# A change to a kernel

A Trainium2 kernel in Tile for eight cores. Each change is traced through the code before it is run; then its result is given, and at the end why.

## The reference

~~~python
import numpy as np
import jax
import jax.numpy as jnp
def _softmax(x, axis=-1):
    return jax.nn.softmax(x, axis=axis)
def _gelu(x):
    return jax.nn.gelu(x, approximate=True)
def _silu(x):
    return jax.nn.silu(x)
def _sigmoid(x):
    return jax.nn.sigmoid(x)
def _layernorm(x, axis=-1, eps=1e-05):
    m = jnp.mean(x, axis=axis, keepdims=True)
    v = jnp.var(x, axis=axis, keepdims=True)
    return (x - m) / jnp.sqrt(v + eps)
def _scatter_add(tgt, idx, src, axis=0):
    return tgt.at[idx].add(src)
def _segment_sum(src, seg, n):
    return jax.ops.segment_sum(src, seg, n)
kernel_name = 'mk_adj_preln_d1_adj_r2_6c73da'
def setup_float32(seed: int=0):
    np.random.seed(seed)
    _w = jnp.asarray
    def _rec_inputs():
        import jax
        import jax.numpy as jnp
        _gk = jax.random.key(0)
        x = -0.0005207 + 1.001 * jax.random.normal(jax.random.fold_in(_gk, 1), (16, 512, 128), jnp.float32)
        _a = jax.random.bernoulli(jax.random.fold_in(_gk, 2), 0.03125, (16, 512, 512))
        _a = jnp.logical_or(_a, jnp.swapaxes(_a, -1, -2))
        _a = jnp.logical_or(_a, jnp.eye(512, dtype=bool))
        _af = _a.astype(jnp.float32)
        _af = _af * jax.random.uniform(jax.random.fold_in(_gk, 3), (16, 512, 512), jnp.float32, 0.05, 1)
        adj = _af
        return (x, adj)
    x, adj = _rec_inputs()
    def _L0_gnn_setup():
        import jax, jax.numpy as jnp
        import numpy as np
        B, N, F = (8, 512, 128)
        OUT, REL = (128, 16)
        NADJ = 7
        key = jax.random.key(0)
        k0, k1, k2, k3, k4 = jax.random.split(key, 5)
        features = jax.random.normal(k0, (B, N, F), dtype=jnp.float32)
        A1 = jax.random.uniform(k1, (B, N, N), dtype=jnp.float32)
        A2 = jax.random.uniform(k2, (B, N, N), dtype=jnp.float32)
        W = jax.random.normal(k3, (NADJ, F + REL, OUT), dtype=jnp.float32) * 0.05
        W_edges = jnp.ones((NADJ, REL), dtype=jnp.float32)
        b = jax.random.uniform(k4, (N, OUT), dtype=jnp.float32, minval=-0.05, maxval=0.05)
        return {'features': features, 'A1': A1, 'A2': A2, 'W': W, 'W_edges': W_edges, 'b': b}
    _L0_gnn_all = _L0_gnn_setup()
    _L0_gnn_in = {k: v for k, v in _L0_gnn_all.items() if k in ('W', 'W_edges', 'b')}
    del _L0_gnn_all
    return {'x': x, 'adj': adj, 'L0_gnn_W': _L0_gnn_in['W'], 'L0_gnn_W_edges': _L0_gnn_in['W_edges'], 'L0_gnn_b': _L0_gnn_in['b']}
def reference_float32(x, adj, L0_gnn_W, L0_gnn_W_edges, L0_gnn_b):
    import jax
    import jax.numpy as jnp
    def _L0_gnn_ref(features, A1, A2, W, W_edges, b):
        import jax, jax.numpy as jnp
        import numpy as np
        B, N, F = (8, 512, 128)
        OUT, REL = (128, 16)
        NADJ = 7
        eye = jnp.zeros_like(A1) + jnp.eye(N, dtype=A1.dtype)
        shifted = jnp.roll(eye, 1, axis=0)
        A_fwd = [A1, A2, shifted]
        A_list = A_fwd + [jnp.swapaxes(a, 1, 2) for a in A_fwd]
        A_list.append(eye)
        A = jnp.stack(A_list, axis=0)
        HW = jnp.einsum('bnf,rfo->rbno', features, W[:, :F]) + jnp.einsum('rd,rdo->ro', W_edges, W[:, F:])[:, None, None, :]
        AHW = jnp.einsum('rbnm,rbmo->rbno', A, HW)
        out = jnp.max(AHW, axis=0) + b
        return out
    h = jnp.maximum(_layernorm(x, axis=-1), 0.0)
    x = x + _L0_gnn_ref(h, adj, adj, L0_gnn_W, L0_gnn_W_edges, L0_gnn_b)
    return x
_drawn_inputs = setup_float32
def setup_float32(seed=0):
    import zlib
    import numpy as np
    out = dict(_drawn_inputs(seed))
    spreads = {'L0_gnn_W_edges': (1.0, 0.2)}
    factors = {'L0_gnn_b': 8.0}
    for name, (base, spread) in spreads.items():
        noise = np.random.default_rng([zlib.crc32(name.encode()), seed]).standard_normal(out[name].shape)
        drawn = base * np.exp(spread * noise) if base else spread * noise
        out[name] = jnp.asarray(drawn.astype(out[name].dtype))
    for name, factor in factors.items():
        out[name] = (out[name] * factor).astype(out[name].dtype)
    return out
def setup_inputs():
    return {k: jnp.asarray(v).astype(jnp.bfloat16) for k, v in setup_float32(0).items()}
def reference(**inputs):
    out = reference_float32(**{k: v.astype(jnp.float32) for k, v in inputs.items()})
    return jax.tree.map(lambda v: v.astype(jnp.bfloat16), out)
~~~

## The kernel

This version passes the check below.

~~~python
import concourse.bass as bass
from concourse import mybir
from concourse.libnrt import (
    PhysicalAddress,
    get_dma_mask_from_physical,
    logical_to_physical_core_id,
)
F32 = mybir.dt.float32
BF = mybir.dt.bfloat16
ACT = mybir.ActivationFunctionType
ALU = mybir.AluOpType
ENG = mybir.EngineType
AX = mybir.AxisListType
CORES = ("core_b", "core_a", "hbm")
SLOT = [r & 1 | (r & 4) >> 1 | (r & 2) << 1 for r in range(8)]
ADJ = (0, 1, 3, 4)
EYE = (2, 5, 6)
def input_shard_spec():
    return {"x": (CORES, None, None), "adj": (CORES, None, None)}
def kernel(tc, ins, outs):
    nc = tc.nc
    x, adj, W, We, b = (ins[k] for k in ("x", "adj", "L0_gnn_W", "L0_gnn_W_edges", "L0_gnn_b"))
    out = outs[0]
    NB, N, F, R, T = 2, 512, 128, 7, 4
    from contextlib import ExitStack
    with ExitStack() as st:
        const = st.enter_context(tc.tile_pool(name="const", bufs=1))
        big = st.enter_context(tc.tile_pool(name="big", bufs=1))
        psM = st.enter_context(tc.tile_pool(name="psM", bufs=4, space=bass.MemoryType.PSUM))
        psO = st.enter_context(tc.tile_pool(name="psO", bufs=4, space=bass.MemoryType.PSUM))
        xs = big.tile([128, NB, T, F], BF, name="xs")
        A = [big.tile([128, T, N], BF, name=f"A{i}") for i in range(NB)]
        Wm = const.tile([128, R, 128], BF, name="Wm")
        Wr = const.tile([16, R, 128], BF, name="Wr")
        WeT = const.tile([16, R], BF, name="WeT")
        bs = const.tile([128, T, 128], BF, name="bs")
        warm = const.tile([128, 128], BF, name="warm")
        ident = const.tile([128, 128], BF, name="ident")
        ones = const.tile([128, 1], BF, name="ones")
        eps = const.tile([128, 1], F32, name="eps")
        rs = [const.tile([128, 4, 32], BF, name=f"rs{i}") for i in range(NB)]
        WeB = const.tile([16, 4, 128], BF, name="WeB")
        cz = const.tile([128, 512], BF, name="cz")
        ccol = const.tile([128, 3], F32, name="ccol")
        sts = const.tile([128, NB, T, 6], F32, name="sts")
        mv = const.tile([128, NB, T, 2], F32, name="mv")
        std = const.tile([128, NB, T], F32, name="std")
        rstd = const.tile([128, NB, T], F32, name="rstd")
        nmr = const.tile([128, NB, T], F32, name="nmr")
        xb = big.tile([128, NB, T, F], BF, name="xb")
        h = [big.tile([128, T, F], BF, name=f"h{i}") for i in range(NB)]
        hT = [big.tile([128, N], BF, name=f"hT{i}") for i in range(NB)]
        AT = [big.tile([128, T, T, 128], BF, name="AT0"), big.tile([128, T, N], BF, name="AT1")]
        xo = big.tile([128, T, F], BF, name="xo")
        G1 = [big.tile([128, N], BF, name=f"G1{i}") for i in range(NB)]
        G2 = [big.tile([128, T, 128], BF, name=f"G2{i}") for i in range(NB)]
        rsT = [big.tile([128, 128], BF, name=f"rsT{i}") for i in range(NB)]
        er = [[big.tile([128, N], BF, name=f"er{i}{k}") for k in range(3)] for i in range(NB)]
        em = [[big.tile([128, N], BF, name=f"em{i}{k}") for k in range(2)] for i in range(NB)]
        ae = [big.tile([128, 4, 4, 128], BF, name=f"ae{i}") for i in range(NB)]
        ah = [big.tile([128, 2, 2, 128], BF, name=f"ah{i}") for i in range(NB)]
        hy = [big.tile([128, T, F], BF, name=f"hy{i}") for i in range(NB)]
        PIECES = [(i, q, 2) for i in range(NB) for q in (0, 2)]
        am = [big.tile([128, 2, F], BF, name=f"am{k}") for k in range(4)]
        om = [big.tile([128, 2, F], BF, name=f"om{k}") for k in range(4)]
        gath = [big.tile([128, 8, 2, F], BF, name=f"gath{k}") for k in range(4)]
        mine = [g[:, 0] for g in gath]
        cp = big.tile([128, 3, N], BF, name="cp")
        acc = const.tile([128, NB, 3], F32, name="acc")
        sp = [big.tile([128, 2, N], BF, name=f"sp{i}") for i in range(NB)]
        with tc.manual_schedule(engines={ENG.PE, ENG.DVE, ENG.Activation, ENG.Pool, ENG.SP}), ExitStack() as st2:
            def ld_x(eng, i):
                eng.dma_start(xs[:, i], x[i].rearrange(("(p t) f -> p t f", "(t p) f -> p t f")[i], t=T))
            def ld_a(eng, i, q):
                eng.dma_start(A[i][:, 2 * q : 2 * q + 2, :], adj[i].rearrange("(t p) m -> p t m", t=T)[:, 2 * q : 2 * q + 2, :])
            ld_x(nc.sync, 0)
            for t in range(T):
                nc.sync.dma_start(A[0][:, t, :], adj[0].rearrange("(p t) m -> p t m", t=T)[:, t, :])
            ld_x(nc.sync, 1)
            with nc.allow_non_contiguous_dma(reason="tiny"):
                nc.sync.dma_start(WeT[:], We.rearrange("r d -> d r"))
            nc.sync.dma_start(Wr[:], W[:, F : F + 16, :].rearrange("r d o -> d r o"))
            nc.sync.dma_start(Wm[:], W[:, 0:F, :].rearrange("r f o -> f r o"))
            nc.sync.dma_start_transpose(AT[1][:], adj[1])
            ld_a(nc.sync, 1, 0)
            ld_a(nc.sync, 1, 1)
            nc.sync.dma_start(bs[:], b.rearrange("(p t) o -> p t o", t=T))
            nc.sync.dma_start(xo[:], x[1].rearrange("(p t) f -> p t f", t=T))
            nc.vector.memset(warm[:], 0.0)
            nc.vector.memset(eps[:], 1e-5)
            nc.gpsimd.memset(ident[:], 0.0)
            nc.gpsimd.affine_select(
                out=ident[:], in_=ident[:], compare_op=ALU.not_equal, fill=1.0, base=0,
                pattern=[[-1, 128]], channel_multiplier=1,
            )
            nc.gpsimd.memset(ones[:], 1.0)
            nc.gpsimd.memset(WeB[:], 0.0)
            for i in range(NB):
                nc.gpsimd.memset(rs[i][:], 0.0)
            def mtile(shape, dt, name):
                return psM.tile(shape, dt, name=name, tag="m")
            pw = mtile([128, N], F32, "pw")
            for _ in range(6):
                nc.tensor.matmul(
                    pw[:].rearrange("p (a c) -> p a c", a=4), lhsT=warm[:],
                    rhs=warm[:].unsqueeze(1).to_broadcast([128, 4, 128]), start=True, stop=True,
                )
            def bn(i, ts):
                for t in ts:
                    nc.vector.bn_stats(sts[:, i, t, :], xs[:, i, t, :])
            def aggr(i, ts):
                for t in ts:
                    nc.vector.bn_aggr(mv[:, i, t, :], sts[:, i, t, :])
            def sqrt(i, a, c):
                nc.scalar.activation(std[:, i, a:c], mv[:, i, a:c, 1], ACT.Sqrt, bias=eps[:], scale=1.0)
            def recip(i, a, c):
                nc.vector.reciprocal(rstd[:, i, a:c], std[:, i, a:c])
            def shift(i, a, c):
                nc.vector.scalar_tensor_tensor(nmr[:, i, a:c], mv[:, i, a:c, 0], -1.0, rstd[:, i, a:c], op0=ALU.mult, op1=ALU.mult)
            def norm(i, ts):
                for t in ts:
                    nc.scalar.activation(h[i][:, t, :], xs[:, i, t, :], ACT.Relu, bias=nmr[:, i, t : t + 1], scale=rstd[:, i, t : t + 1])
            P, H = {}, {}
            def at_pe(i, q):
                pt = psO.tile([128, T, 2, 128], BF, name="pt", tag="o")
                P["at", i, q] = pt
                for t in range(2):
                    for t1 in range(T):
                        nc.tensor.transpose(pt[:, t1, t, :], A[i][:, 2 * q + t, t1::4], ident[:])
            def at_ev(i, q):
                (nc.scalar.copy if (i, q) == (0, 0) else nc.vector.tensor_copy)(AT[i][:, :, 2 * q : 2 * q + 2, :], P["at", i, q][:])
            def rs2_pe(i):
                pr = P["rs", i]
                for t1 in range(T):
                    for k in range(2):
                        nc.tensor.matmul(pr[:, 1, t1 : t1 + 1], lhsT=sp[i][:, k, t1::4], rhs=ones[:], start=k == 0, stop=k == 1)
            def asum(i):
                nc.gpsimd.tensor_tensor(sp[i][:, 0:2], A[i][:, 0:2, :], A[i][:, 2:4, :], op=ALU.add)
            def rs1_dve(i, ts):
                for t in ts:
                    nc.vector.tensor_scalar(cp[:, t], A[i][:, t, :], 1.0, 0.0, op0=ALU.mult, op1=ALU.add, accum_out=acc[:, i, t : t + 1])
            def rs1_pe(i):
                P["rs", i] = pr = psO.tile([128, 2, 4], F32, name="pr", tag="o")
                for t in range(1 - i, T):
                    for t1 in range(T):
                        nc.tensor.matmul(pr[:, 0, t : t + 1], lhsT=AT[i][:, t1, t::4] if i else AT[i][:, t1, t, :], rhs=ones[:], start=(t1 == 0), stop=(t1 == T - 1))
            def rs_ev(i):
                a = 1 - i
                nc.vector.tensor_copy(
                    rs[i][:, :, a:8], P["rs", i][:].rearrange("p d t -> p (d t)")[:, a:8].unsqueeze(1).to_broadcast([128, 4, 8 - a])
                )
            def rst_pe(i):
                P["rt", i] = pq = psO.tile([128, 128], BF, name="pq", tag="o")
                nc.tensor.transpose(pq[:], rs[i][:].rearrange("p g d -> p (g d)"), ident[:])
            def rst_ev(i):
                (nc.vector.tensor_copy, nc.scalar.copy)[i](rsT[i][:], P["rt", i][:])
            def ht_pe(i):
                P["ht", i] = ph = mtile([128, N], BF, "ph")
                for t in (0, 1, 3, 2):
                    nc.tensor.transpose(ph[:, t * 128 : (t + 1) * 128], h[i][:, t, :], ident[:])
            def ht_ev(i):
                (nc.scalar.copy, nc.vector.tensor_copy)[i](hT[i][:], P["ht", i][:])
            def g2_pe(i, ts=range(T)):
                if 0 in ts:
                    P["g2", i] = mtile([128, N], F32, "pg2")
                pg = P["g2", i]
                for t in ts:
                    nc.tensor.matmul(pg[:], lhsT=h[i][:, t, :], rhs=A[i][:, t, :], start=(t == 0), stop=(t == T - 1))
            def g1_pe(i, a=0, c=T):
                P["g1", i, a] = pg = mtile([128, N], F32, "pg1")
                for t in range(T):
                    v = AT[i][:, t].rearrange("j (p t) -> j t p", t=T) if i else AT[i][:, t]
                    nc.tensor.matmul(
                        pg[:, 0 : 128 * (c - a)].rearrange("f (t p) -> f t p", p=128), lhsT=h[i][:, t, :], rhs=v[:, a:c],
                        start=(t == 0), stop=(t == T - 1),
                    )
            def g2_ev(i):
                nc.scalar.copy(G2[i][:], P["g2", i][:].rearrange("f (p t) -> f t p", t=T))
            def g1_ev(i, a=0, c=T, b=0):
                nc.scalar.copy(G1[i][:, 128 * a : 128 * c], P["g1", i, b][:, 128 * (a - b) : 128 * (c - b)])
            def eye_pe(i, k):
                P["e", i, k] = po = mtile([128, N], F32, "pe")
                nc.tensor.matmul(po[:], lhsT=Wm[:, EYE[k], :], rhs=hT[i][:], start=True, stop=True)
            def eye_ev(i, k):
                nc.scalar.activation(er[i][k][:], P["e", i, k][:], ACT.Identity, bias=ccol[:, k : k + 1], scale=1.0)
            def eye_max(i):
                nc.vector.tensor_tensor(em[i][0][:], er[i][0][:], er[i][1][:], op=ALU.max)
            def eye_last(i):
                nc.vector.tensor_tensor(em[i][1][:], em[i][0][:], er[i][2][:], op=ALU.max)
            def em_pe(i, ts=range(T)):
                if i == 0:
                    pf = psO.tile([128, T, 128], BF, name="pf", tag="o")
                else:
                    pf = mtile([128, T, 128], BF, "pf")
                for t in ts:
                    P["em", i, t // 2] = pf
                    nc.tensor.transpose(pf[:, t, :], em[i][1][:, t::4] if i else em[i][1][:, t * 128 : (t + 1) * 128], ident[:])
            def bias(i):
                def mm(t, po, c, first):
                    nc.tensor.matmul(
                        po.rearrange("p r o -> p (r o)"), lhsT=rsT[i][32 * t : 32 * t + 32, :],
                        rhs=cz[32 * t : 32 * t + 32, 128 * c : 128 * (c + po.shape[1])], start=first, stop=not first,
                    )
                for t in range(T):
                    P["o", i, t] = psO.tile([128, 4, 128], F32, name="po", tag="o")
                    H[i, t] = P["o", i, t][:, 0:2], P["o", i, t][:, 2:4]
                    if (i, t) == (0, 0):
                        adj_pe(0, 0)
                if i == 1:
                    P["o", 1, "x"] = px = mtile([128, 2, 128], F32, "px")
                    H[1, 1] = px[:], H[1, 1][1]
                for t in range(T):
                    if (i, t) == (1, 1):
                        mm(1, H[1, 1][1], 2, True)
                    else:
                        mm(t, P["o", i, t][:], 0, (i, t) != (0, 0))
                if i == 1:
                    mm(1, H[1, 1][0], 0, True)
            def adj_pe(i, t, part=(1, 0)):
                first = (i, t) == (0, 0)
                for h in part:
                    lhsT, r = ((G1[i][:, t * 128 : (t + 1) * 128], 0), (G2[i][:, t, :], 3))[h]
                    nc.tensor.matmul(
                        H[i, t][h].rearrange("p r o -> p (r o)"), lhsT=lhsT, rhs=Wm[:, r : r + 2, :].rearrange("f r o -> f (r o)"),
                        start=first and h == 1, stop=(h == 0 or (i, t) == (1, 1)) and not first,
                    )
            def half_ev(i, t):
                nc.scalar.copy(ae[i][:, t, 2:4], H[i, t][1])
            def half_max(i, t):
                nc.vector.tensor_tensor(ah[i][:, t % 2], H[i, t][0], ae[i][:, t, 2:4], op=ALU.max)
            def adj_red(i, t):
                nc.vector.tensor_reduce(am[2 * i + t // 2][:, t % 2, :], P["o", i, t][:].rearrange("p r o -> p o r"), axis=AX.X, op=ALU.max)
            def adj_ev(i, t):
                nc.scalar.copy(ae[i][:, t], P["o", i, t][:])
            def adj_max1(i, t, step):
                if step == 0:
                    nc.vector.tensor_tensor(ah[i][:, t % 2], ae[i][:, t, 0:2, :], ae[i][:, t, 2:4, :], op=ALU.max)
                else:
                    nc.vector.tensor_tensor(am[2 * i + t // 2][:, t % 2, :], ah[i][:, t % 2, 0, :], ah[i][:, t % 2, 1, :], op=ALU.max)
            def fin_max(k, a=0, c=2):
                i, t0, n = PIECES[k]
                nc.vector.tensor_tensor(om[k][:, a:c], P["em", i, t0 // 2][:, t0 + a : t0 + c, :], am[k][:, a:c], op=ALU.max)
            def fin_add(k, a=0, c=2):
                i, t0, n = PIECES[k]
                nc.vector.tensor_tensor(mine[k][:, a:c], om[k][:, a:c], xb[:, i, t0 + a : t0 + c, :], op=ALU.add)
            def hy_norm(i, ts):
                for t in ts:
                    nc.vector.tensor_scalar(hy[i][:, t, :], xs[:, i, t, :], mv[:, i, t, 0:1], rstd[:, i, t : t + 1], op0=ALU.subtract, op1=ALU.mult)
            def hy_relu(i, a, c):
                nc.vector.tensor_scalar(h[i][:, a:c, :], hy[i][:, a:c, :], 0.0, None, op0=ALU.max)
            bn(0, (0, 1))
            aggr(0, (0, 1))
            sqrt(0, 0, 2)
            bn(0, (2, 3))
            recip(0, 0, 2)
            aggr(0, (2, 3))
            sqrt(0, 2, 4)
            hy_norm(0, (0, 1))
            recip(0, 2, 4)
            hy_relu(0, 0, 2)
            shift(0, 2, 4)
            hy_norm(0, (3,))
            norm(0, (2,))
            at_pe(0, 0)
            hy_relu(0, 3, 4)
            at_ev(0, 0)
            at_pe(0, 1)
            at_ev(0, 1)
            for g, r in enumerate(ADJ):
                nc.gpsimd.tensor_copy(WeB[:, g, 4 * (g // 2) :: 33], WeT[:, r : r + 1].to_broadcast([16, 4]))
            asum(0)
            ow = out.rearrange("(c i) (p t) o -> c i p t o", i=NB, t=T)
            cc = st2.enter_context(
                tc.collective(
                    replica_groups=[list(range(8))], shared_outs=[g[:, 1:] for g in gath], sems=2 * len(PIECES)
                )
            )
            asum(1)
            nc.gpsimd.tensor_tensor(xb[:, 1], xo[:], bs[:], op=ALU.add)
            g2_pe(0, (0, 1))
            pc = psO.tile([128, 3], F32, name="pc", tag="o")
            for k, r in enumerate(EYE):
                nc.tensor.matmul(pc[:, k : k + 1], lhsT=Wr[:, r, :], rhs=WeT[:, r : r + 1], start=True, stop=True)
            pz = psO.tile([128, 512], F32, name="pz", tag="o")
            for g, r in enumerate(ADJ):
                nc.tensor.matmul(pz[:, g * 128 : (g + 1) * 128], lhsT=WeB[:, g, :], rhs=Wr[:, r, :], start=True, stop=True)
            nc.scalar.copy(cz[:], pz[:])
            ht_pe(0)
            ht_ev(0)
            g2_pe(0, (2, 3))
            bn(1, range(T))
            aggr(1, range(T))
            rs1_dve(0, (0,))
            nc.vector.tensor_copy(ccol[:], pc[:])
            sqrt(1, 0, 4)
            g2_ev(0)
            recip(1, 0, 4)
            g1_pe(0)
            g1_ev(0)
            hy_norm(1, range(T))
            nc.vector.tensor_copy(rs[0][:, :, 0:1], acc[:, 0, 0:1].unsqueeze(1).to_broadcast([128, 4, 1]))
            rs1_pe(0)
            rs2_pe(0)
            rs_ev(0)
            hy_relu(1, 0, 4)
            for k in range(3):
                eye_pe(0, k)
                eye_ev(0, k)
            rst_pe(0)
            rst_ev(0)
            ht_pe(1)
            ht_ev(1)
            bias(0)
            adj_pe(0, 1)
            adj_pe(0, 2)
            adj_pe(0, 3)
            eye_max(0)
            nc.vector.tensor_tensor(xb[:, 0], xs[:, 0], bs[:], op=ALU.add)
            adj_red(0, 0)
            eye_pe(1, 0)
            adj_red(0, 1)
            adj_ev(0, 3)
            eye_ev(1, 0)
            eye_last(0)
            for k in (1, 2):
                eye_pe(1, k)
                eye_ev(1, k)
            rs1_pe(1)
            rs2_pe(1)
            g2_pe(1, (0,))
            em_pe(0)
            g2_pe(1, (1,))
            adj_red(0, 2)
            rs_ev(1)
            adj_max1(0, 3, 0)
            for t in range(2):
                fin_max(0, t, t + 1)
            adj_max1(0, 3, 1)
            for t in range(2):
                fin_add(0, t, t + 1)
            g2_pe(1, (2,))
            rst_pe(1)
            g2_pe(1, (3,))
            rst_ev(1)
            g2_ev(1)
            for t in range(2):
                fin_max(1, t, t + 1)
            eye_max(1)
            for t in range(2):
                fin_add(1, t, t + 1)
            eye_last(1)
            g1_pe(1, 0, 2)
            g1_ev(1, 0, 1)
            g1_ev(1, 1, 2)
            bias(1)
            adj_pe(1, 0)
            adj_pe(1, 1)
            half_ev(1, 1)
            em_pe(1, (0, 1))
            g1_pe(1, 2, 4)
            em_pe(1, (2, 3))
            g1_ev(1, 2, 3, 2)
            g1_ev(1, 3, 4, 2)
            for h in (1, 0):
                for t in (2, 3):
                    adj_pe(1, t, (h,))
            adj_ev(1, 2)
            adj_red(1, 0)
            half_max(1, 1)
            fin_max(2, 0, 1)
            adj_max1(1, 1, 1)
            fin_add(2, 0, 1)
            fin_max(2, 1, 2)
            fin_add(2, 1, 2)
            adj_red(1, 3)
            adj_max1(1, 2, 0)
            fin_max(3, 1, 2)
            adj_max1(1, 2, 1)
            fin_add(3, 1, 2)
            fin_max(3, 0, 1)
            fin_add(3, 0, 1)
            def sends(k, q):
                if k == 2 and SLOT[q] == 1:
                    return [slice(0, 2)]
                return [slice(t, t + 1) for t in ((1, 0) if k == 3 else (0, 1))]
            for arm in tc.SwitchCoreId([ENG.Pool, ENG.SP], n=512):
                rank = arm.logical % 8
                base = arm.logical - rank
                node = arm.node_id_4
                phys = [logical_to_physical_core_id(base + q, node, trn_type="TRN2") for q in range(8)]
                dst = PhysicalAddress.from_phys(phys[0], node_id=node)
                masks = [get_dma_mask_from_physical(p, phys[0]) for p in phys]
                bits = [bin(m).count("1") for m in masks]
                if rank == 0:
                    cc.wait_entry_barrier(synchronizes=[g[:, 1:] for g in gath])
                    order = [(k, a, c) for k in range(4) for a, c in ((0, 1), (1, 4), (4, 8))]
                    order.insert(1, order.pop(3))
                    for k, a, c in order:
                        i, t0, n = PIECES[k]
                        if c > 1:
                            cc.wait_inc(
                                cc.sems[2 * k + a // 4], sum(bits[q] * len(sends(k, q)) for q in range(1, 8) if a <= SLOT[q] < c),
                                acquire=[gath[k][:, max(a, 1) : c]],
                            )
                        nc.sync.dma_start(
                            ow[a:c, i, :, t0 : t0 + n].rearrange("c p t o -> p c t o"), gath[k][:, a:c],
                        )
                else:
                    for k, (i, t0, n) in enumerate(PIECES):
                        for t in sends(k, rank):
                            cc.remote_dma(
                                gath[k][:, SLOT[rank], t], mine[k][:, t], remote_sem=cc.sems[2 * k + SLOT[rank] // 4],
                                pid=dst.pnc, routing_id=dst.rid, dma_engine_mask=masks[rank],
                            )
~~~

## The check

Each version is built for the chip and then run in the instruction-level simulator with its race detector on. The run must end, and the outputs must be finite and agree with the reference within bounds. A version can fail by a data race, a semaphore race, a deadlock, NaN or inf, wrong values, a read of memory that it has not written, or a refusal by the build. The simulator fills memory that was never written with NaN and refuses most reads of bytes that still belong to an earlier tile. Tile gives a tile its slot at its first write; tiles of one tag take their slots in the order in which the code first writes them, while other ready work may be reordered; a deadlock over slots is found when the kernel is built.

## Change 1, to the kernel above

~~~diff
--- before.py
+++ after.py
@@ -71,20 +71,17 @@
         with tc.manual_schedule(engines={ENG.PE, ENG.DVE, ENG.Activation, ENG.Pool, ENG.SP}), ExitStack() as st2:
             def ld_x(eng, i):
                 eng.dma_start(xs[:, i], x[i].rearrange(("(p t) f -> p t f", "(t p) f -> p t f")[i], t=T))
-            def ld_a(eng, i, q):
-                eng.dma_start(A[i][:, 2 * q : 2 * q + 2, :], adj[i].rearrange("(t p) m -> p t m", t=T)[:, 2 * q : 2 * q + 2, :])
             ld_x(nc.sync, 0)
-            for t in range(T):
-                nc.sync.dma_start(A[0][:, t, :], adj[0].rearrange("(p t) m -> p t m", t=T)[:, t, :])
+            for q in (slice(0, 1), slice(1, 2), slice(2, 4)):
+                nc.sync.dma_start(A[0][:, q, :], adj[0].rearrange("(p t) m -> p t m", t=T)[:, q, :])
             ld_x(nc.sync, 1)
             with nc.allow_non_contiguous_dma(reason="tiny"):
                 nc.sync.dma_start(WeT[:], We.rearrange("r d -> d r"))
             nc.sync.dma_start(Wr[:], W[:, F : F + 16, :].rearrange("r d o -> d r o"))
+            nc.sync.dma_start(bs[:], b.rearrange("(p t) o -> p t o", t=T))
             nc.sync.dma_start(Wm[:], W[:, 0:F, :].rearrange("r f o -> f r o"))
             nc.sync.dma_start_transpose(AT[1][:], adj[1])
-            ld_a(nc.sync, 1, 0)
-            ld_a(nc.sync, 1, 1)
-            nc.sync.dma_start(bs[:], b.rearrange("(p t) o -> p t o", t=T))
+            nc.sync.dma_start(A[1][:], adj[1].rearrange("(t p) m -> p t m", t=T))
             nc.sync.dma_start(xo[:], x[1].rearrange("(p t) f -> p t f", t=T))
             nc.vector.memset(warm[:], 0.0)
             nc.vector.memset(eps[:], 1e-5)
@@ -206,6 +203,7 @@
                     H[i, t] = P["o", i, t][:, 0:2], P["o", i, t][:, 2:4]
                     if (i, t) == (0, 0):
                         adj_pe(0, 0)
+                        ht_pe(1)
                 if i == 1:
                     P["o", 1, "x"] = px = mtile([128, 2, 128], F32, "px")
                     H[1, 1] = px[:], H[1, 1][1]
@@ -276,7 +274,6 @@
                 )
             )
             asum(1)
-            nc.gpsimd.tensor_tensor(xb[:, 1], xo[:], bs[:], op=ALU.add)
             g2_pe(0, (0, 1))
             pc = psO.tile([128, 3], F32, name="pc", tag="o")
             for k, r in enumerate(EYE):
@@ -297,57 +294,56 @@
             recip(1, 0, 4)
             g1_pe(0)
             g1_ev(0)
-            hy_norm(1, range(T))
+            hy_norm(1, (0, 1, 2))
             nc.vector.tensor_copy(rs[0][:, :, 0:1], acc[:, 0, 0:1].unsqueeze(1).to_broadcast([128, 4, 1]))
             rs1_pe(0)
             rs2_pe(0)
             rs_ev(0)
+            hy_norm(1, (3,))
             hy_relu(1, 0, 4)
             for k in range(3):
                 eye_pe(0, k)
                 eye_ev(0, k)
             rst_pe(0)
             rst_ev(0)
-            ht_pe(1)
+            bias(0)
             ht_ev(1)
-            bias(0)
-            adj_pe(0, 1)
-            adj_pe(0, 2)
-            adj_pe(0, 3)
-            eye_max(0)
-            nc.vector.tensor_tensor(xb[:, 0], xs[:, 0], bs[:], op=ALU.add)
-            adj_red(0, 0)
-            eye_pe(1, 0)
-            adj_red(0, 1)
+            for t in (1, 2, 3):
+                adj_pe(0, t)
+            adj_ev(0, 2)
             adj_ev(0, 3)
-            eye_ev(1, 0)
-            eye_last(0)
-            for k in (1, 2):
+            for k in range(3):
                 eye_pe(1, k)
                 eye_ev(1, k)
+            em_pe(0)
             rs1_pe(1)
+            g2_pe(1, (0,))
             rs2_pe(1)
-            g2_pe(1, (0,))
-            em_pe(0)
-            g2_pe(1, (1,))
-            adj_red(0, 2)
-            rs_ev(1)
+            g2_pe(1, (1, 2))
+            rst_pe(1)
+            g2_pe(1, (3,))
+            rst_ev(1)
+            g2_ev(1)
+            eye_max(0)
+            adj_red(0, 0)
+            eye_last(0)
+            adj_red(0, 1)
+            nc.vector.tensor_tensor(xb[:, 0], xs[:, 0], bs[:], op=ALU.add)
             adj_max1(0, 3, 0)
             for t in range(2):
                 fin_max(0, t, t + 1)
             adj_max1(0, 3, 1)
             for t in range(2):
                 fin_add(0, t, t + 1)
-            g2_pe(1, (2,))
-            rst_pe(1)
-            g2_pe(1, (3,))
-            rst_ev(1)
-            g2_ev(1)
-            for t in range(2):
-                fin_max(1, t, t + 1)
+            adj_max1(0, 2, 0)
+            rs_ev(1)
+            fin_max(1, 1, 2)
+            adj_max1(0, 2, 1)
+            fin_add(1, 1, 2)
+            fin_max(1, 0, 1)
             eye_max(1)
-            for t in range(2):
-                fin_add(1, t, t + 1)
+            fin_add(1, 0, 1)
+            nc.vector.tensor_tensor(xb[:, 1], xo[:], bs[:], op=ALU.add)
             eye_last(1)
             g1_pe(1, 0, 2)
             g1_ev(1, 0, 1)
@@ -382,7 +378,7 @@
             def sends(k, q):
                 if k == 2 and SLOT[q] == 1:
                     return [slice(0, 2)]
-                return [slice(t, t + 1) for t in ((1, 0) if k == 3 else (0, 1))]
+                return [slice(t, t + 1) for t in ((1, 0) if k in (1, 3) else (0, 1))]
             for arm in tc.SwitchCoreId([ENG.Pool, ENG.SP], n=512):
                 rank = arm.logical % 8
                 base = arm.logical - rank
~~~

### Trace

1. The hunks, in the diff's order.
 - (a) `ld_a` goes. `A[0]` arrives in three DMAs (t 0, t 1, t 2:4), `A[1]` in one, and `bs` is loaded before `Wm`.
 - (b) `bias` now calls `ht_pe(1)` after `adj_pe(0, 0)`: psM tile `ph`, reads `h[1]`.
 - (c) The Pool add into `xb[:, 1]` goes.
 - (d) `hy_norm(1, ...)` is split 3 + 1, `ht_ev(1)` follows `bias(0)`, `adj_ev(0, 2)` replaces `adj_red(0, 2)`, the eye, em, rs, rst and g2 calls are reordered, and `xb[:, 1]` is added on DVE.
 - (e) `sends` gives order (1, 0) for k = 1 too.

2. Hunk (a). `A[0][:, q, :]` over 0:1, 1:2, 2:4 covers t = 0..3 once with the same `(p t)` view. `A[1]` in one DMA has source and destination [128, 4, 512] with the same `(t p)` view as the two `ld_a` calls. No other call of `ld_a` remains: `ld_a(nc.sync, 1, 0)` and `ld_a(nc.sync, 1, 1)` are both removed. `bs` goes to its own tile. Closed.

3. Hunk (b). Does `ht_pe(1)` run once, with `h[1]` ready? The guard `if (i, t) == (0, 0)` admits one call, and the top-level call is removed. `h[1]` comes from `hy_relu(1, 0, 4)`, traced before `bias(0)`, after all four `hy_norm(1, ...)` slices. `P["ht", 1]` is set before `ht_ev(1)`. The psM order is pw, pg2, ph, pg1, pe, pe, pe, ph(1). The eighth tile reuses a slot of the first four, the last of which `g1_ev(0)` drains earlier. Closed by that line.

4. Hunk (c) with the end of (d). `xb[:, 1]` is now written by `nc.vector.tensor_tensor(xb[:, 1], xo[:], bs[:], op=ALU.add)`, SBUF operands of equal shape [128, 4, 128]. Its first reader is `fin_add(2, 0, 1)`, much later on DVE. `xb[:, 0]` is written before `fin_add(0, ...)`. Closed.

5. Hunk (d), pieces 0 and 1. `fin_max(0, ...)` reads `am[0][:, 0]` and `am[0][:, 1]`, from `adj_red(0, 0)` and `adj_red(0, 1)`, both earlier. `fin_max(1, 1, 2)` reads `am[1][:, 1]`, from `adj_max1(0, 3, 1)`. `fin_max(1, 0, 1)` reads `am[1][:, 0]`, from `adj_max1(0, 2, 1)`, also earlier. `adj_max1(0, 2, 0)` reads `ae[0][:, 2]`, filled by `adj_ev(0, 2)`, and writes `ah[0][:, 0]`, while t = 3 uses `ah[0][:, 1]`. No clash.

6. Hunk (d), the eye chain of batch 0. `em_pe(0)` transposes `em[i][1][:, t * 128 : (t + 1) * 128]` into `pf`. Who writes `em[0][1]`? Only `eye_last(0)`: `tensor_tensor(em[i][1][:], em[i][0][:], er[i][2][:], op=ALU.max)`.
 Before the change the trace order was `eye_max(0)`, `eye_last(0)`, then `em_pe(0)`. After it the order is `eye_pe/eye_ev(1, 0..2)`, `em_pe(0)`, `rs1_pe(1)`, `g2_pe(1, ...)`, `rst_pe(1)`, `rst_ev(1)`, `g2_ev(1)`, and only then `eye_max(0)`, `adj_red(0, 0)`, `eye_last(0)`.
 Could PE and DVE, being separate engines, still put the write first? Dependencies come from the tile's access history in the order of the calls. At `em_pe(0)` that history is empty, so no read-after-write edge exists. When `eye_last(0)` is traced it sees an earlier read, so its edge is write-after-read: it waits for the transposes. The transposes therefore precede the write on every schedule.
 Does an earlier write fill `em[0][1]`? The `big` pool has bufs=1 and the tile has the name `em01`; no memset or DMA touches it. So the four transposes, t = 0..3, read 128 x 512 bf16 that were never written, from a tile that has not had its first write. Followed to a failure.

7. The row sums of batch 1. `rst_pe(1)` reads `rs[1]`, and `rs_ev(1)` now stands after `adj_max1(0, 2, 0)`, far behind it. Here bytes do exist: `nc.gpsimd.memset(rs[i][:], 0.0)`. The transpose reads zeros, `rsT[1]` is zero, and `bias(1)` contributes zero in place of row sum times relation constant. Those terms are not zero in the reference (`W_edges` is near 1), so batch 1 would hold finite wrong values. A second failure of the same kind, met after step 6 in PE order.

8. Could the slot waits turn this into a deadlock first? The psO order is pt, pt, pc, pz, pr0, pq0, po00..po03, pf, pr1, pq1, then po10..po13. po02 and po03 are released by `adj_ev(0, 2)` and `adj_ev(0, 3)` on ScalarE. po00 is released by `adj_red(0, 0)` on DVE, behind `eye_max(0)`, which needs only `er[0][0]` and `er[0][1]`. If `pf` takes po00's slot, PE waits for `adj_red(0, 0)`, which stands before `eye_last(0)` and so does not wait for `em_pe(0)`. `pr1` may wait for `adj_red(0, 1)`, behind `eye_last(0)`, which waits for the already issued `em_pe(0)`. `pq1` waits at most for the release of one of po00..po03. `rs_ev(1)` waits for `rst_pe(1)`, and neither is behind the other in a ring. No cycle found.

9. PSUM groups. `rs2_pe(1)` now follows `g2_pe(1, (0,))`, and `g2_pe(1, (1, 2))` follows that. The g2 tile is in psM and `pr` in psO, two live tiles in separate banks, so `start=k == 0` on `pr` does not clear the bits of g2's bank; the Trainium skill's PSUM page confines that clearing to the bank and quadrants written. `ht_pe(1)` between `adj_pe(0, 0)` and the first `mm` writes another bank as well, so po00's bits stay. Closed.

10. Hunk (e). For k = 1 the slices are `slice(1, 2)` and `slice(0, 1)`, still two. The wait uses `len(sends(k, q))`, so its total is the same as before. `fin_add(1, 1, 2)` precedes `fin_add(1, 0, 1)`, matching the order. Closed.

11. Ranking. Step 6 comes first and is certain: `em_pe(0)` reads a tile whose only writer is traced later and is made to wait for that read. Such a read is either refused outright or returns the NaN fill. The unwritten read itself is the earlier event. Step 7 would give wrong values even without it. The expected end is a failure through a read of memory never written.

Verdict before the run: it reads memory that it has not written, or goes out of bounds (chance of passing: 3 in 100).

### Result

The version produced NaN or inf.

~~~text
concourse.bass_interp.WorkerFailure: Worker process crashed during simulation: 1 (exit code 1), 2 (exit code 1), 3 (exit code 1), 4 (exit code 1), 5 (exit code 1), 6 (exit code 1), 7 (exit code 1), 8 (exit code 1)
Worker 1 raised bass_rust.NonfiniteError: pf_365 has 16384 nan elements, 100%
(The other workers' errors are in this exception's `raised`, and on stderr.)
~~~

## Trying a fix

Step 6 found this fault. Worker 1's `pf_365` is `em_pe(0)`'s tile, and 16384 elements is one 128 x 128 transpose, 100% NaN from `em[0][1]`. The repair must trace `eye_last(0)` first. Step 7's slip is the same: `rs_ev(1)` must precede `rst_pe(1)`.

~~~diff
--- before.py
+++ after.py
@@ -316,4 +316,7 @@
                 eye_pe(1, k)
                 eye_ev(1, k)
+            eye_max(0)
+            adj_red(0, 0)
+            eye_last(0)
             em_pe(0)
             rs1_pe(1)
@@ -321,11 +324,4 @@
             rs2_pe(1)
             g2_pe(1, (1, 2))
-            rst_pe(1)
-            g2_pe(1, (3,))
-            rst_ev(1)
-            g2_ev(1)
-            eye_max(0)
-            adj_red(0, 0)
-            eye_last(0)
             adj_red(0, 1)
             nc.vector.tensor_tensor(xb[:, 0], xs[:, 0], bs[:], op=ALU.add)
@@ -338,4 +334,8 @@
             adj_max1(0, 2, 0)
             rs_ev(1)
+            rst_pe(1)
+            g2_pe(1, (3,))
+            rst_ev(1)
+            g2_ev(1)
             fin_max(1, 1, 2)
             adj_max1(0, 2, 1)
~~~

Both transposes now follow the writes they read, and each engine keeps the call order that the change gave it. The new risk is a ring of waits. `em_pe(0)` waits for `eye_last(0)`, which needs nothing later from PE; `rst_pe(1)` waits for `rs_ev(1)`, whose DVE predecessors need only `pf`, already issued. `pr1` can wait for `adj_red(0, 1)`, which also runs freely. A pass is likely, short of a second hidden fault. Chance of passing: 90 in 100.

The patched version passed the check.

The patched code calls both writers before the transposes that read them, and the run passed; neither move was tested alone, and the patched version was not run on a chip. The patch cures both faults. PE now waits for DVE at both reads, as the data require; `g2_pe(1, (3,))` and `g2_ev(1)` do not depend on `rs_ev(1)` and could stand before `rst_pe(1)`, which was not tried. The forecast's "need only `pf`" is false: `adj_red(0, 1)` also needs `po01`, and `adj_max1(0, 2, 0)` needs `ae[0][:, 2]`.

## Why change 1 failed

The deciding rule comes from Tile's dependency tracking: order follows the calls, so a read traced before its writer never waits for it. Before the change, `eye_last(0)` stood ahead of `em_pe(0)` and `rs_ev(1)` ahead of `rst_pe(1)`.

On a chip (not run) the transposes would take whatever SBUF held. `fin_max(0, ...)` and `fin_max(1, ...)` would carry that into batch 0.

The trace in hindsight. Step 6 decided it.

Step 11 is right that "The unwritten read itself is the earlier event", but the simulator served that read, and the reported event is NaN in the transpose's output. The verdict drawn from step 11 therefore named the wrong kind of failure.

The result closes step 8's slot-deadlock doubt for the failing version: such a deadlock is found when the kernel is built, and this version reached the simulator. The patched version was built too.

Step 7's second fault was masked by the NaN, and no run shows it alone.

To carry over. When a reordering moves a read or a write, on any engine, find the writer whose value each read needs and confirm that it is still called first. Tile turns a writer called later into one that waits for the read.
